# A change to a kernel

A Trainium2 kernel in raw Bass. Each change is traced through the code before it is run; then its result is given, and at the end why.

## The inputs

The reference program's inputs, by name, type and shape:

~~~text
x: float32 [2, 2048, 512]
ctx_1024: float32 [2, 128, 512]
mask_BxS2_ik0: int32 [2, 128]
g_xattn: float32 [1]
g_ffn: float32 [1]
L0_xattn_w_q: float32 [512, 512]
L0_xattn_w_kv: float32 [512, 1024]
L0_xattn_w_proj: float32 [512, 512]
L0_xattn_b_proj: float32 [512]
L0_xattn_g_x: float32 [512]
L0_xattn_b_x: float32 [512]
L0_xattn_g_kv: float32 [512]
L0_xattn_b_kv: float32 [512]
L0_ffn_ln_gamma: float32 [512]
L0_ffn_ln_beta: float32 [512]
L0_ffn_fc1_q: int32 [512, 2048]
L0_ffn_fc1_scales: float32 [4, 2048]
L0_ffn_fc1_bias: float32 [2048]
L0_ffn_fc2_q: int32 [2048, 512]
L0_ffn_fc2_scales: float32 [16, 512]
L0_ffn_fc2_bias: float32 [512]
~~~

## The kernel

This version passes the check below. Parts that the changes do not touch are left out, as marked.

~~~python
from contextlib import ExitStack
import numpy as np
import concourse.bass as bass
from concourse import mybir
F32 = mybir.dt.float32
F32R = mybir.dt.float32r
F16 = mybir.dt.float16
BF16 = mybir.dt.bfloat16
I32 = mybir.dt.int32
ALU = mybir.AluOpType
ACT = mybir.ActivationFunctionType
AX = mybir.AxisListType
P = 128
HEAD = 32
HG = P // HEAD
CHUNK = 512
EPS = 1e-5
FILL = -1e9
def after(eng, semaphore, count):
    if not isinstance(count, int) or count > 0:
        eng.wait_ge(semaphore, count)
def build(nc, x, ctx, mask, g_xattn, g_ffn, w_q, w_kv, w_proj, b_proj, g_x, b_x, g_kv, b_kv,
          ln_gamma, ln_beta, fc1_q, fc1_scales, fc1_bias, fc2_q, fc2_scales, fc2_bias, out):
    B, S, D = x.shape
    KEYS = ctx.shape[1]
    F = fc1_q.shape[1]
    KB = D // P
    FB = F // P
    TT = CHUNK // P
    NCHUNK = B * S // CHUNK
    SCALE = HEAD ** -0.5
    assert B == 2 and KEYS == P and KB == HG and FB % 4 == 0 and NCHUNK % 2 == 0
# ... lines 33 to 35 left out
    x1_dram = nc.dram_tensor("x1_dram", (B, S, D), F32, kind="Internal").ap()
# ... lines 37 to 40 left out
    def sems(scope, *names):
        return [scope.enter_context(nc.semaphore(n)) for n in names]
    with ExitStack() as whole:
        def sb(name, shape, dt, scope=whole):
            return scope.enter_context(nc.sbuf_tensor(name, shape, dt))
        ident = sb("ident", [P, P], F32)
        cols = sb("cols", [P, 6 * KB + FB], F32)
        gx_c, bx_c, gkv_c, bkv_c, lng_c, lnb_c = (cols[:, KB * n:KB * n + KB] for n in range(6))
        b1_c = cols[:, 6 * KB:6 * KB + FB]
        gates = sb("gates", [P, 2], F32)
        half_gate = sb("half_gate", [P, 1], F32)
# ... lines 52 to 58 stand in the diff
        xt_hi = [sb(f"xt_hi{n}", [P, KB, CHUNK], F32R) for n in range(2)]
        xt_lo = [sb(f"xt_lo{n}", [P, KB, CHUNK], F32R) for n in range(2)]
        stats, mean_var = sb("x_stats", [P, TT, 6], F32), sb("x_mean_var", [P, TT, 2], F32)
        ln_a, ln_r1, ln_b, ln_c, ln_r2, ln_s2, ln_r, u_scale = (
            sb(n, [P, TT], F32) for n in ("ln_a", "ln_r1", "ln_b", "ln_c", "ln_r2", "ln_s2", "ln_r", "u_scale"))
# ... lines 64 to 69 stand in the diff
                    ("s1_raw", [P, FB // GROUP, KB, GROUP * P], F32), ("q1_raw", [P, FB // GROUP, KB, GROUP * P], I32),
                    ("s2_raw", [P, FB, D], F32), ("q2_raw", [P, FB, D], I32)))
        def load_w1(eng, n):
            cols = slice(GROUP * P * n, GROUP * P * (n + 1))
            eng.dma_start(q1_raw[:, n, :, :], fc1_q.rearrange("(k p) f -> p k f", p=P)[:, :, cols]).then_inc(w1_loaded[n], 16)
            eng.dma_start(s1_raw[:, n, :, :], fc1_scales[:, cols].partition_broadcast(P)).then_inc(w1_loaded[n], 16)
        with ExitStack() as attn:
            def ab(name, shape, dt):
                return sb(name, shape, dt, attn)
            wq_hi = ab("wq_hi", [P, KB, D], F32R)
            wp_hi, wp_lo = ab("wp_hi", [P, KB, D], F32R), ab("wp_lo", [P, KB, D], F32R)
            v_parts = [ab(f"v{n}", [P, B, D], BF16) for n in range(3)]
            minus_row = ab("minus_row", [P, HG, KEYS], F32R)
            wq_lo = ab("wq_lo", [P, KB, D], F32R)
            k_hi, k_lo = (ab(n, [P, B, KB, HG, KEYS], F32R) for n in ("k_hi", "k_lo"))
            fill_col = ab("fill_col", [P, B], F32)
            ones16 = ab("ones16", [P, HEAD], BF16)
            bp_rows = ab("bp_rows", [P, D], F32)
# ... lines 88 to 90 left out
def split_product(nc, out, stationary, moving, blocks=None):
    n = len(stationary)
    for k in blocks or range(n):
        (s_hi, s_lo), (m_hi, m_lo) = stationary[k], moving[k]
        nc.tensor.matmul(out, s_hi, m_hi, start=(k == 0), stop=False)
        nc.tensor.matmul(out, s_hi, m_lo, start=False, stop=False)
        last = nc.tensor.matmul(out, s_lo, m_hi, start=False, stop=(k == n - 1))
# ... lines 98 to 104 stand in the diff
         "max_row", "ident", "expo", "gx_c", "bx_c", "gkv_c", "bkv_c", "x_chunks", "x_tiles", "x1_tiles", "ctx", "mask",
         "cols", "gates", "half_gate", "b2_rows"))
    B, D, KB, FB, TT, KEYS, NCHUNK, SCALE = (g(n) for n in ("B", "D", "KB", "FB", "TT", "KEYS", "NCHUNK", "SCALE"))
    (x_in, x_norm, xt_f, xt_hi, xt_lo, stats, mean_var, ln_a, ln_r1, ln_b, ln_c, ln_r2, ln_s2, ln_r, u_scale, lng_c, lnb_c,
     x1_chunks) = (g(n) for n in ("x_in", "x_norm", "xt_f", "xt_hi", "xt_lo", "stats", "mean_var", "ln_a", "ln_r1", "ln_b",
                                  "ln_c", "ln_r2", "ln_s2", "ln_r", "u_scale", "lng_c", "lnb_c", "x1_chunks"))
    vectors = [g(n) for n in ("g_x", "b_x", "g_kv", "b_kv", "ln_gamma", "ln_beta", "fc1_bias")]
    NV = 6 * KB + FB
    UNITS = NCHUNK * KB
# ... lines 114 to 117 left out
    with ExitStack() as scope:
        def sb(name, shape, dt):
            return scope.enter_context(nc.sbuf_tensor(name, shape, dt))
        def sem(name):
            return scope.enter_context(nc.semaphore(name))
        q_f = [sb(f"q_f{n}", [P, CHUNK], F32) for n in range(2)]
        q_hi = [sb(f"q_hi{n}", [P, CHUNK], F32R) for n in range(4)]
        q_lo = [sb(f"q_lo{n}", [P, CHUNK], F32R) for n in range(4)]
        maxima = [sb(f"maxima{n}", [P, TT, HG], F32) for n in range(2)]
        with ExitStack() as early:
            def tmp(name, shape, dt):
                return early.enter_context(nc.sbuf_tensor(name, shape, dt))
            vec_rows = tmp("vec_rows", [NV, P], F32)
            ctx_sb = tmp("ctx_sb", [P, B, D], F32)
            ctx_t = tmp("ctx_t", [P, KB, B * KEYS], F32)
            mask_rows = tmp("mask_rows", [P, B * KEYS], I32)
            mask_col = tmp("mask_col", [P, B], I32)
            wkv = tmp("wkv", [P, KB, 2 * D], F32)
            wq_raw, wp_raw = tmp("wq_raw", [P, KB, D], F32), tmp("wp_raw", [P, KB, D], F32)
            valid, masked = tmp("valid", [P, B * KEYS], F32), tmp("masked", [P, B * KEYS], F32)
# ... lines 138 to 141 left out
            v_rest = tmp("v_rest", [P, B, D], F32)
            minus_f = tmp("minus_f", [P, HG, KEYS], F32)
            ctx_bn, ctx_mv = tmp("c_stats", [P, B, 6], F32), tmp("c_mean_var", [P, B, 2], F32)
            k_full = tmp("k_full", [P, KB, B * KEYS], F32)
        p_f = [sb(f"p_f{n}", [P, CHUNK], F32) for n in range(HG)]
        p_hi = [sb(f"p_hi{n}", [P, CHUNK], F16) for n in range(HG)]
        p_lo = [sb(f"p_lo{n}", [P, CHUNK], F16) for n in range(HG)]
        inv_den = sb("inv_den", [P, CHUNK], F32)
        o_f = [sb(f"o_f{n}", [P, CHUNK], F32) for n in range(2)]
        o_hi = [sb(f"o_hi{n}", [P, KB, CHUNK], F32R) for n in range(2)]
        o_lo = [sb(f"o_lo{n}", [P, KB, CHUNK], F32R) for n in range(2)]
        x_res = [sb(f"x_res{n}", [P, D], F32) for n in range(2)]
        x1_out = [sb(f"x1_out{n}", [P, D], F32) for n in range(2)]
        def psum(name):
            return scope.enter_context(nc.psum_tensor(name, [P, 512], F32))
# ... lines 157 to 159 left out
        ps_qm = psum("ps_qm")
        ps_xp = psum("ps_xp")
        ps_ctx, ps_cols = ps_max, ps_o
        ps_k, ps_v = [ps_s[0], ps_s[1], ps_den, ps_max[0]], [ps_o, ps_den]
        (vec_loaded, ctx_loaded, mask_loaded, gate_loaded, wkv_loaded, wq_loaded, wp_loaded, bias_loaded, ident_ready,
         pool_step, dve_step, vec_t, cols_ready, tanh_ready, ctx_stats, ctx_rstd, ctx_normed, ctx_turned, ctx_t_ready,
         k_done, k_taken, k_zeroed, v_done, wq_hi_ready, wq_lo_ready, wp_hi_ready, wp_lo_ready, bias_scaled,
         fill_ready, k_hi_ready, k_lo_ready, v_first, v_rest_ready, v_second, v_ready, wp_scaled, minus_ready, setup_over) = (sem(n) for n in (
             "vec_loaded", "ctx_loaded", "mask_loaded", "gate_loaded", "wkv_loaded", "wq_loaded", "wp_loaded",
             "bias_loaded", "ident_ready", "pool_step", "dve_step", "vec_t", "cols_ready", "tanh_ready", "ctx_stats",
             "ctx_rstd", "ctx_normed", "ctx_turned", "ctx_t_ready", "k_done", "k_taken", "k_zeroed", "v_done",
             "wq_hi_ready", "wq_lo_ready", "wp_hi_ready", "wp_lo_ready", "bias_scaled", "fill_ready", "k_hi_ready",
# ... lines 172 to 178 stand in the diff
         proj_done, x1_ready, res_biased) = (sem(n) for n in (
             "stats_some", "stats_ready", "ln_step", "rstd_ready", "norm_ready", "xt_turned", "xt_f_ready",
             "xt_hi_ready", "xt_lo_ready", "q_done", "q_f_ready", "q_hi_ready", "q_lo_ready", "max_done",
             "max_taken", "max_turned", "max_row_ready", "s_done", "p_f_ready", "p_hi_ready", "p_lo_dve",
             "p_lo_pool", "pv_done", "den_inv", "o_f_ready", "o_hi_ready", "o_lo_ready", "proj_done", "x1_ready",
             "res_biased"))
        def real(i, k, n):
            return not isinstance(i, int) or 0 <= PER * i + k < n
# ... lines 187 to 190 left out
                step(0, k)
            with eng.Fori(1, LOOPS - 1) as i:
                for k in range(PER):
                    step(i, k)
            for k in range(LAST - PER * (LOOPS - 1)):
                step(LOOPS - 1, k)
        def load_vectors(eng, which):
# ... lines 198 to 203 stand in the diff
            def load_x(i, c):
                if real(i, KB * c, UNITS + KB):
                    n = 2 * i + c
                    source = x_chunks[c % 2, i + c // 2, :, :, :] if real(i, KB * c, UNITS) else x1_chunks[0, 0, :, :, :]
                    if not real(i, KB * c, UNITS):
                        for stored in x1_stored:
                            sp.wait_ge(stored, 16 * TT // 2)
                    sp.lower_val(source.offset * 4)
                    after(sp, norm_ready, TT * n)
                    sp.dma_start(x_in[:, :, :], source).then_inc(x_loaded, 16)
            def step(i, k):
                if isinstance(i, int) and PER * i + k == UNITS - 2:
                    sp.wait_ge(q_done, UNITS)
                    g("load_w1")(sp, 0)
# ... lines 218 to 220 left out
                if real(i, tile, UNITS):
                    c, t = tile // KB, tile % KB
                    source = x_tiles[c % 2, i + c // 2, t, :, :]
                    sp.lower_val(source.offset * 4)
                    after(sp, x1_ready, PER * i + tile - 1)
                    sp.dma_start(x_res[t % 2][:, :], source).then_inc(res_loaded[t % 2], 16)
                tile = k - 5
                if real(i, tile, UNITS):
                    c, t = tile // KB, tile % KB
                    target = x1_tiles[c % 2, i + c // 2, t, :, :]
                    sp.lower_val(target.offset * 4)
                    after(sp, x1_ready, PER * i + tile + 1)
                    sp.dma_start(target, x1_out[t % 2][:, :]).then_inc(x1_stored[t % 2], 16)
            def load_context():
                sp.dma_start(ctx_sb[:, :, :], ctx.rearrange("b p d -> p b d")).then_inc(ctx_loaded, 16)
                load_vectors(sp, range(0, 5))
            def load_weights():
                sp.dma_start(wkv[:, :, :], g("w_kv").rearrange("(k p) n -> p k n", p=P)).then_inc(wkv_loaded, 16)
                sp.dma_start(wq_raw[:, :, :], g("w_q").rearrange("(k p) n -> p k n", p=P)).then_inc(wq_loaded, 16)
                sp.dma_start(wp_raw[:, :, :], g("w_proj").rearrange("(k p) n -> p k n", p=P)).then_inc(wp_loaded, 16)
# ... lines 241 to 248 stand in the diff
                v, c, m = PER * i + k, (k // KB) % 2, k % KB
                if 0 in blocks:
                    after(pe, xt_hi_ready, KB * (2 * i + k // KB + 1))
                    after(pe, xt_lo_ready, KB * (2 * i + k // KB + 1))
                    after(pe, q_f_ready, v)
                    after(pe, max_row_ready, v - 1)
                block = slice(m * P, (m + 1) * P)
                last = split_product(nc, ps_qm[:, :], [(wq_hi[:, n, block], wq_lo[:, n, block]) for n in range(KB)],
# ... lines 257 to 259 left out
            def scores_for_max(i, k, tiles):
                v, b, m = PER * i + k, (k // KB) % 2, k % KB
                after(pe, q_hi_ready, v + 1)
                for t in tiles:
                    after(pe, max_taken, TT * v + t - 1)
                    nc.tensor.matmul(ps_max[t % 2][:, :], q_hi[k % 4][:, t * P:(t + 1) * P],
                                     k_hi[:, b, m, :, :].rearrange("p j n -> p (j n)"),
                                     start=True, stop=True).then_inc(max_done, 1)
            def turn_maxima(i, k):
# ... lines 269 to 272 left out
                for t in range(TT):
                    last = nc.tensor.transpose(ps_qm[0:HG, t * P:(t + 1) * P], maxima[k % 2][:, t, :], ident[:, :])
                last.then_inc(max_turned, 1)
            def scores(i, k, j):
# ... lines 277 to 280 left out
                after(pe, p_hi_ready, HG * v + j - 1)
                to = ps_s[j % 2][:, :]
                nc.tensor.matmul(to, k_hi[:, b, m, j, :], q_hi[k % 4][:, :], start=True, stop=False)
                nc.tensor.matmul(to, k_hi[:, b, m, j, :], q_lo[k % 4][:, :], start=False, stop=False)
                nc.tensor.matmul(to, k_lo[:, b, m, j, :], q_hi[k % 4][:, :], start=False, stop=False)
                nc.tensor.matmul(to, minus_row[:, j, :], max_row[k % 2][:, :], start=False, stop=True).then_inc(s_done, 1)
            def weighted_values(i, k):
                v, b, m = PER * i + k, (k // KB) % 2, k % KB
                after(pe, p_hi_ready, HG * (v + 1))
                after(pe, p_lo_dve, (HG - 1) * (v + 1))
# ... lines 291 to 293 left out
                for n, (part, probs) in enumerate(terms):
                    for j in range(HG):
                        h = HG * m + j
                        nc.tensor.matmul(ps_o[HEAD * j:HEAD * (j + 1), :], part[:, b, h * HEAD:(h + 1) * HEAD], probs[j][:, :],
                                         start=(n == 0), stop=(n == len(terms) - 1))
                for n, probs in enumerate((p_hi, p_lo)):
                    for j in range(HG):
                        last = nc.tensor.matmul(ps_den[HEAD * j:HEAD * (j + 1), :], ones16[:, :], probs[j][:, :],
                                                start=(n == 0), stop=(n == 1))
                last.then_inc(pv_done, 1)
            def turn_x(i, k):
# ... lines 305 to 307 left out
                after(pe, x1_ready, job - AHEAD - 5)
                for t in range(TT):
                    last = nc.tensor.transpose(ps_xp[:, t * P:(t + 1) * P], x_norm[:, t, n * P:(n + 1) * P], ident[:, :])
                last.then_inc(xt_turned, 1)
            def project(i, k, blocks):
                tile, c, t = PER * i + k, (k // KB) % 2, k % KB
                chunk = 2 * i + k // KB
# ... lines 315 to 325 stand in the diff
            def step(i, k):
                first, second = range(KB // 2), range(KB // 2, KB)
                if real(i, k + 1, UNITS):
                    scores_for_max(i, k + 1, (0, 1))
                if real(i, k + 2, UNITS):
                    queries(i, k + 2, first)
                if real(i, k + 1, UNITS):
# ... lines 333 to 351 left out
            def turn_context():
# ... lines 353 to 356 left out
                for k in range(KB):
                    if k >= 2:
                        pe.wait_ge(ctx_t_ready, k - 1)
                    for b in range(B):
                        last = nc.tensor.transpose(ps_ctx[k % 2][:, b * KEYS:(b + 1) * KEYS], ctx_sb[:, b, k * P:(k + 1) * P],
# ... lines 362 to 364 left out
            def keys(m):
                pe.wait_ge(wkv_loaded, 16)
                for k in range(KB):
                    last = nc.tensor.matmul(ps_k[m][:, 0:B * KEYS], wkv[:, k, m * P:(m + 1) * P], ctx_t[:, k, :],
# ... lines 369 to 375 left out
            def values():
                pe.wait_ge(cols_ready, 1)
                for b in range(B):
                    if b == 1:
                        pe.wait_ge(k_taken, 3)
                    for k in range(KB):
                        last = nc.tensor.matmul(ps_v[b][:, :], ctx_t[:, k, b * KEYS:(b + 1) * KEYS], wkv[:, k, D:2 * D],
                                                start=(k == 0), stop=(k == KB - 1))
                    last.then_inc(v_done, 1)
            def first_maxima():
                pe.wait_ge(k_hi_ready, 1)
            def first_scores():
                pe.wait_ge(k_lo_ready, 1)
                pe.wait_ge(minus_ready, 1)
            def first_values():
# ... lines 391 to 403 stand in the diff
                v = PER * i + k
                after(act, q_done, v + 1)
                after(act, q_hi_ready, v - 1)
                after(act, q_lo_ready, v - 1)
                nc.scalar.activation(q_f[k % 2][:, :], ps_qm[:, :], ACT.Identity, scale=SCALE).then_inc(q_f_ready, 1)
            def probabilities(i, k, j):
                v, b = PER * i + k, (k // KB) % 2
                if isinstance(i, int) and v == 0 and j == 0:
                    act.wait_ge(fill_ready, 1)
                    act.wait_ge(setup_over, 2)
                after(act, s_done, HG * v + j + 1)
                if j == HG - 1:
                    after(act, p_lo_pool, v)
                else:
                    after(act, p_lo_dve, (HG - 1) * (v - 1) + j + 1)
# ... lines 419 to 421 left out
            def take_x(i, k):
# ... lines 423 to 427 left out
                nc.scalar.activation(xt_f[n % 2][:, :], ps_xp[:, :], ACT.Identity, bias=shift[:, n:n + 1],
                                     scale=gain[:, n:n + 1]).then_inc(xt_f_ready, 1)
            def take_maxima(i, k):
                v = PER * i + k
                after(act, max_turned, v + 1)
                after(act, s_done, HG * (v - 1))
                nc.scalar.copy(max_row[k % 2][0:HG, :], ps_qm[0:HG, :]).then_inc(max_row_ready, 1)
            def outputs_hi(i, k):
# ... lines 436 to 438 left out
                nc.scalar.copy(o_hi[c][:, m, :], o_f[k % 2][:, :]).then_inc(o_hi_ready, 1)
            def step(i, k):
# ... lines 441 to 446 left out
                if real(i, k, UNITS):
                    for j in range(HG):
# ... lines 449 to 451 left out
            def small_loads():
# ... lines 453 to 461 left out
                nc.scalar.mul(half_gate[:, :], gates[:, 1:2], 0.5).then_inc(tanh_ready, 1)
                act.wait_ge(cols_ready, 1)
                for k in range(KB):
                    act.wait_ge(ctx_turned, k + 1)
                    nc.scalar.activation(ctx_t[:, k, :], ps_ctx[k % 2][:, 0:B * KEYS], ACT.Identity,
                                         bias=bkv_c[:, k:k + 1], scale=gkv_c[:, k:k + 1]).then_inc(ctx_t_ready, 1)
            def query_weights():
                act.wait_ge(wq_loaded, 16)
                nc.scalar.copy(wq_hi[:, :, :], wq_raw[:, :, :]).then_inc(wq_hi_ready, 1)
            def projection_weights():
# ... lines 472 to 475 left out
                nc.scalar.copy(wp_hi[:, :, :], wp_raw[:, :, :]).then_inc(wp_hi_ready, 1)
                act.wait_ge(bias_loaded, 32)
                nc.scalar.activation(bp_rows[:, :], bp_rows[:, :], ACT.Identity, scale=gates[:, 0:1]).then_inc(bias_scaled, 1)
                nc.scalar.activation(b2_rows[:, :], b2_rows[:, :], ACT.Identity, scale=half_gate[:, :])
            def values_first_part():
                for b in range(B):
                    act.wait_ge(v_done, b + 1)
                    nc.scalar.copy(v_parts[0][:, b, :], ps_v[b][:, :]).then_inc(v_first, 1)
            def values_second_part():
# ... lines 485 to 492 stand in the diff
                v = PER * i + k
                after(dve, q_f_ready, v + 1)
                after(dve, s_done, HG * (v - 3))
                nc.vector.tensor_copy(q_hi[k % 4][:, :], q_f[k % 2][:, :]).then_inc(q_hi_ready, 1)
            def take_max(i, k):
                v = PER * i + k
                after(dve, max_turned, v - 1)
                for t in range(TT):
                    after(dve, max_done, TT * v + t + 1)
                    nc.vector.reduce_max(maxima[k % 2][:, t, :], ps_max[t % 2][:, :].rearrange("p (j n) -> p j n", j=HG),
# ... lines 503 to 514 left out
            def probabilities_lo(i, k, j):
                v = PER * i + k
                if isinstance(i, int) and v == 0 and j == 0:
                    dve.wait_ge(setup_over, 2)
                after(dve, p_f_ready, HG * v + j + 1)
                after(dve, p_hi_ready, HG * v + j + 1)
                nc.vector.tensor_tensor(p_lo[j][:, :], p_f[j][:, :], p_hi[j][:, :], ALU.subtract).then_inc(p_lo_dve, 1)
            def x_hi(i, k):
                c, n, chunk = k // KB, k % KB, 2 * i + k // KB
                after(dve, xt_f_ready, PER * i + k + 1)
                after(dve, q_done, KB * (chunk - 1))
                nc.vector.tensor_copy(xt_hi[c % 2][:, n, :], xt_f[n % 2][:, :]).then_inc(xt_hi_ready, 1)
            def add_residual(i, k):
                tile = PER * i + k
                after(dve, proj_done, tile + 1)
# ... lines 530 to 536 stand in the diff
                chunk = 2 * i + c
                after(dve, x_loaded, 16 * (chunk + 1))
                for t in range(TT):
                    nc.vector.bn_stats(stats[:, t, :], x_in[:, t, :]).then_inc(stats_some, 1)
                after(dve, rstd_ready, chunk)
                after(dve, stats_some, TT * (chunk + 1))
                nc.vector.memset(pause[:, :], 0.0)
# ... lines 544 to 583 left out
            def context_rows():
                nc.vector.memset(k_hi[:, :, :, :, :].bitcast(F32), 0.0)
# ... lines 586 to 609 left out
            def key_parts():
                dve.wait_ge(wq_hi_ready, 1)
                half = slice(0, KB // 2)
                nc.vector.tensor_tensor(wq_lo[:, half, :], wq_raw[:, half, :], wq_hi[:, half, :].bitcast(F32),
                                        ALU.subtract).then_inc(wq_lo_ready, 1)
                for m in range(KB):
                    dve.wait_ge(k_done, m + 1)
                    last = nc.vector.tensor_tensor(k_full[:, m, :], ps_k[m][:, 0:B * KEYS], valid[:, :], ALU.mult)
                    last.then_inc(k_taken, 1)
            def key_means():
                dve.wait_ge(k_taken, KB)
                link(nc.vector.reduce_sum(k_sum[:, :, :], k_full[:, :, :].rearrange("p m (b k) -> p m b k", b=B), AX.X))
                for b in range(B):
                    last = nc.vector.tensor_scalar(k_mean[:, :, b], k_sum[:, :, b], inv_divisor[:, b:b + 1], None, ALU.mult)
                link(last)
                for m in range(KB):
                    for b in range(B):
                        keys = slice(b * KEYS, (b + 1) * KEYS)
                        last = nc.vector.scalar_tensor_tensor(
# ... lines 629 to 639 stand in the diff
                dve.wait_ge(k_zeroed, 1)
                for j in range(HG):
                    at = slice(HEAD * j, HEAD * (j + 1))
# ... lines 643 to 651 stand in the diff
                    nc.vector.tensor_tensor(v_rest[:, b, :], ps_v[b][:, :], v_parts[0][:, b, :], ALU.subtract).then_inc(v_rest_ready, 1)
                for b in range(B):
                    dve.wait_ge(v_second, b + 1)
                    last = nc.vector.tensor_tensor(v_parts[2][:, b, :], v_rest[:, b, :], v_parts[1][:, b, :], ALU.subtract)
# ... lines 656 to 662 stand in the diff
                v = PER * i + k
                after(pool, q_hi_ready, v + 1)
                after(pool, s_done, HG * (v - 3))
                nc.gpsimd.tensor_tensor(q_lo[k % 4][:, :], q_f[k % 2][:, :], q_hi[k % 4][:, :].bitcast(F32),
                                        ALU.subtract).then_inc(q_lo_ready, 1)
            def bias_residual(i, k):
                tile = PER * i + k
                after(pool, res_loaded[k % 2], 8 * (tile - k % 2) + 16)
                nc.gpsimd.tensor_tensor(x_res[k % 2][:, :], x_res[k % 2][:, :], bp_rows[:, :], ALU.add).then_inc(res_biased, 1)
            def outputs_lo(i, k):
# ... lines 673 to 675 left out
                nc.gpsimd.tensor_tensor(o_lo[c][:, m, :], o_f[k % 2][:, :], o_hi[c][:, m, :].bitcast(F32),
# ... lines 677 to 683 left out
            def probabilities_lo(i, k, j):
                v = PER * i + k
                if isinstance(i, int) and v == 0:
                    pool.wait_ge(setup_over, 2)
                after(pool, p_f_ready, HG * v + j + 1)
                after(pool, p_hi_ready, HG * v + j + 1)
                nc.gpsimd.tensor_tensor(p_lo[j][:, :], p_f[j][:, :], p_hi[j][:, :], ALU.subtract).then_inc(p_lo_pool, 1)
            def row_scales(i, c):
# ... lines 692 to 697 left out
                nc.gpsimd.tensor_tensor(ln_a[:, :], var, eps[:, :], ALU.add).then_inc(ln_step, 1)
# ... lines 699 to 705 left out
                nc.gpsimd.tensor_tensor(ln_a[:, :], ln_c[:, :], eps[:, :], ALU.add).then_inc(ln_step, 1)
# ... lines 707 to 715 left out
            def step(i, k):
# ... lines 717 to 724 left out
                if real(i, k, UNITS):
                    probabilities_lo(i, k, HG - 1)
# ... lines 727 to 733 left out
            def constants():
# ... lines 735 to 739 left out
                nc.gpsimd.memset(eps[:, :], EPS)
# ... lines 741 to 743 left out
                link(nc.gpsimd.tensor_scalar(var_eps[:, :], ctx_mv[:, :, 1], EPS, None, ALU.add))
                nc.gpsimd.tensor_tensor(ctx_r[:, :], var_eps[:, :], expo[:, 0, 0:B], ALU.pow).then_inc(ctx_rstd, 1)
            def maxima_constants():
# ... lines 747 to 749 left out
                link(nc.gpsimd.affine_select(out=minus_f[:, :, :], in_=minus_f[:, :, :], compare_op=ALU.not_equal,
                                             fill=-1.0, base=0, pattern=[[-1, HG], [0, KEYS]], channel_multiplier=1))
# ... lines 752 to 757 left out
            def projection_weights_lo():
                pool.wait_ge(wp_hi_ready, 1)
                for k in range(KB):
                    last = nc.gpsimd.tensor_tensor(wp_lo[:, k, :], wp_raw[:, k, :], wp_hi[:, k, :].bitcast(F32), ALU.subtract)
                last.then_inc(wp_lo_ready, 1)
                nc.gpsimd.memset(pool_pause[:, :], 0.0).then_inc(setup_over, 1)
            def first_outputs():
                pool.wait_ge(bias_scaled, 1)
                pool.wait_ge(k_lo_ready, B)
            every_step(pool, step, {-8: constants, -6: maxima_constants, -4: query_weights_lo, -1: projection_weights_lo,
# ... lines 768 to 774 stand in the diff
         "fc2_q", "fc2_scales", "s1_raw", "q1_raw", "s2_raw", "q2_raw", "load_w1", "w1_loaded", "w2_loaded"))
    x1_norm, ht_f, ht_hi, ht_lo = (g(n) for n in ("x_norm", "xt_f", "xt_hi", "xt_lo"))
    stats, mean_var, ln_a, ln_r1, ln_b, ln_c, ln_r2, ln_s2, ln_r, u_scale = (
        g(n) for n in ("stats", "mean_var", "ln_a", "ln_r1", "ln_b", "ln_c", "ln_r2", "ln_s2", "ln_r", "u_scale"))
    D, KB, FB, TT, NCHUNK, GROUP = (g(n) for n in ("D", "KB", "FB", "TT", "NCHUNK", "GROUP"))
    LAG = 2
    PER = 2 * FB
    STEPS = NCHUNK * FB
    LOOPS = STEPS // PER
    with ExitStack() as scope:
        def sb(name, shape, dt):
            return scope.enter_context(nc.sbuf_tensor(name, shape, dt))
        def sem(name):
            return scope.enter_context(nc.semaphore(name))
# ... lines 789 to 798 stand in the diff
        ps_h = [psum("ps_h0"), psum("ps_h1")]
        ps_z = [psum(f"ps_z{t}") for t in range(TT)]
        x1_loaded = [sem("x1_loaded0"), sem("x1_loaded1")]
        out_stored = [sem("out_stored0"), sem("out_stored1")]
        (stats_some, stats_ready, ln_step, scales_ready, norm_ready, sum_ready, base_ready, h_turned, h_f_ready,
         h_hi_ready, h_lo_ready, y_done, y_f_ready, y_hi_ready, y_lo_ready, z_used, out_ready, w_ready, w_hi_ready,
         w1_ready, w2_ready) = (
            sem(n) for n in ("f_stats_some", "f_stats_ready", "f_ln_step", "f_scales_ready", "f_norm_ready",
# ... lines 807 to 817 left out
        def real(i, k):
            return not isinstance(i, int) or 0 <= PER * i + k < STEPS
# ... lines 820 to 822 left out
        w_steps = {}
        for n in range(PIECES):
            w_steps[2 * n - 3 if n else -2] = (0, n)
            w_steps[2 * n] = (1, n)
        w_order = [w_steps[k] for k in sorted(w_steps)]
        def w_parts(w, n):
            at = w_order.index((w, n))
            if w == 0:
                first = 2 * n % GROUP * P
                parts = [a[:, 2 * n // GROUP, :, first:first + 2 * P] for a in (w1_hi, w1_lo, s1_raw, q1_raw)]
                whole = w_f[at % 2][:, :].rearrange("p (k c) -> p k c", k=KB)
            else:
                parts = [a[:, 2 * n:2 * (n + 1), :] for a in (w2_hi, w2_lo, s2_raw, q2_raw)]
                whole = w_f[at % 2][:, :].rearrange("p (f d) -> p f d", f=2)
            return (*parts, whole, at)
        block = scope.enter_context(nc.Block())
        @block.sync
        def _(sp):
            def load_w2(n):
                blocks = slice(GROUP * n, GROUP * (n + 1))
                sp.dma_start(q2_raw[:, blocks, :], fc2_q.rearrange("(f p) d -> p f d", p=P)[:, blocks, :])\
                    .then_inc(w2_loaded[n], 16)
                sp.dma_start(s2_raw[:, blocks, :], fc2_scales[blocks, :].partition_broadcast(P)).then_inc(w2_loaded[n], 16)
            def step(i, k):
                c, f = k // FB, k % FB
                if isinstance(i, int) and i == 0 and k == -2:
                    for n in range(FB // GROUP):
                        if n > 0:
                            load_w1(sp, n)
# ... lines 852 to 857 stand in the diff
                    sp.dma_start(x1[(c + 1) % 2][:, :, :], source)\
                        .then_inc(x1_loaded[(c + 1) % 2], 16)
                if f == EVACUATE and real(i, FB * (c - 1)):
                    chunk = 2 * i + c - 1
                    target = out_chunks[(c - 1) % 2, i + (c - 1) // 2, :, :, :]
                    sp.lower_val(target.offset * 4)
                    after(sp, out_ready, TT * (chunk + 1))
                    sp.dma_start(target, x1[(c - 1) % 2][:, :, :]).then_inc(out_stored[(c - 1) % 2], 16)
            every_step(sp, step)
            for s in out_stored:
                sp.wait_ge(s, 16 * (NCHUNK // 2))
        @block.tensor
        def _(pe):
            def hidden(i, k):
                s, c, f = PER * i + k, (k // FB) % 2, k % FB
                if isinstance(i, int) and i == 0 and k < FB:
# ... lines 874 to 878 left out
                cols = slice(f % GROUP * P, (f % GROUP + 1) * P)
                split_product(nc, ps_y[f % 2][:, :], [(w1_hi[:, f // GROUP, n, cols], w1_lo[:, f // GROUP, n, cols]) for n in range(KB)],
                              [(ht_hi[c][:, n, :], ht_lo[c][:, n, :]) for n in range(KB)]).then_inc(y_done, 1)
            def sums(i, k):
                s, f = PER * i + k, k % FB
                if isinstance(i, int) and i == 0 and k < FB:
# ... lines 885 to 887 left out
                for t in range(TT):
                    if f == 0:
                        after(pe, out_ready, TT * (2 * i + k // FB - 1) + t + 1)
                    tokens = slice(t * P, (t + 1) * P)
                    hi, lo = y_hi[f % 4][:, tokens], y_lo[f % 4][:, tokens]
# ... lines 893 to 913 left out
        @block.scalar
        def _(act):
            def weights_hi(w, n):
                hi, lo, scales, integers, whole, at = w_parts(w, n)
                after(act, w_ready, at + 1)
                if w == 0:
                    nc.scalar.copy(hi, whole).then_inc(w_hi_ready, 1)
# ... lines 921 to 934 stand in the diff
                    after(act, h_turned, job + 1)
                    after(act, h_hi_ready, job - 1)
# ... lines 937 to 947 stand in the diff
                after(dve, y_hi_ready, s + 1)
                nc.vector.tensor_tensor(y_lo[f % 4][:, :], y_f[f % 2][:, :], y_hi[f % 4][:, :].bitcast(F32),
                                        ALU.subtract).then_inc(y_lo_ready, 1)
            def split_h(i, c, n):
                chunk = 2 * i + c
                after(dve, h_f_ready, KB * (chunk - 1) + n + 1)
                after(dve, y_done, FB * (chunk - 1))
# ... lines 955 to 958 left out
            def take_sums(i, c):
# ... lines 960 to 962 left out
                for t in range(TT):
                    out_t = x1[c % 2][:, t, :]
                    nc.vector.tensor_tensor(out_t, ps_z[t][:, :], out_t, ALU.add).then_inc(out_ready, 1)
            def weights(w, n):
                hi, lo, scales, integers, whole, at = w_parts(w, n)
                after(dve, (w1_loaded, w2_loaded)[w][2 * n // GROUP], 32)
                after(dve, (w1_ready, w2_ready)[w_order[at - 2][0]], w_order[at - 2][1] + 1 if at >= 2 else 0)
                nc.vector.scalar_tensor_tensor(out=whole, in0=integers, scalar=-128.0, in1=scales,
                                               op0=ALU.add, op1=ALU.mult).then_inc(w_ready, 1)
                after(dve, w_hi_ready, at + 1)
                if w == 0:
                    nc.vector.tensor_tensor(lo, whole, hi.bitcast(F32), ALU.subtract).then_inc(w1_ready, 1)
                else:
                    nc.vector.scalar_tensor_tensor(out=lo, in0=whole, scalar=half_gate[:, :], in1=hi.bitcast(F32),
# ... lines 977 to 988 stand in the diff
                if f == STATS:
                    after(dve, x1_loaded[b], 16 * (i + (c + 1) // 2 + b))
                    after(dve, stats_ready, chunk - 1)
                    for t in range(TT):
                        nc.vector.bn_stats(stats[:, t, :], x1[b][:, t, :]).then_inc(stats_some, 1)
                    after(dve, scales_ready, chunk - 1)
                    after(dve, stats_some, TT * chunk)
                    nc.vector.memset(pause[:, :], 0.0)
# ... lines 997 to 1008 left out
                if f == BASE:
                    for t in range(TT):
                        after(dve, norm_ready, TT * (chunk - 1) + t + 1)
                        nc.vector.scalar_tensor_tensor(out=x1[b][:, t, :], in0=x1_norm[:, t, :], scalar=u_scale[:, t:t + 1],
                                                       in1=x1[b][:, t, :], op0=ALU.mult, op1=ALU.add).then_inc(sum_ready, 1)
            every_step(dve, step)
        @block.gpsimd
        def _(pool):
            def step(i, k):
# ... lines 1018 to 1021 left out
                if f == SCALES:
# ... lines 1023 to 1027 left out
                    nc.gpsimd.tensor_tensor(ln_a[:, :], var, eps[:, :], ALU.add).then_inc(ln_step, 1)
# ... lines 1029 to 1035 left out
                    nc.gpsimd.tensor_tensor(ln_a[:, :], ln_c[:, :], eps[:, :], ALU.add).then_inc(ln_step, 1)
# ... lines 1037 to 1042 left out
                if f == BASE:
                    for t in range(TT):
                        after(pool, sum_ready, TT * chunk + t + 1)
                        nc.gpsimd.tensor_tensor(x1[b][:, t, :], x1[b][:, t, :], b2_rows[:, :], ALU.add).then_inc(base_ready, 1)
# ... lines 1047 to 1064 left out
~~~

## The check

Each version is built for the chip and then run in the instruction-level simulator with its race detector on. The run must end, and the outputs must be finite and agree with the reference within bounds. A version can fail by a data race, a semaphore race, a deadlock, NaN or inf, wrong values, a read of memory that it has not written, or a refusal by the build. The simulator fills memory that was never written with NaN and refuses most reads of bytes that still belong to an earlier tile. The race detector takes semaphore waits and drains, with what follows from them, as order. Queue order serves between TensorE's matmuls and transposes, except in the row-tile case below; on another engine it does not order a compute instruction's write after an earlier compute instruction's read, whatever the distance. It also counts as data races, when nothing orders them, two engines on one PSUM bank and 32-partition quadrant, reads included; two matmuls from different row tiles of one tiling mode into one bank and quadrant; and two Pool instructions in which different Q7 cores both read or both write the same 16 partitions, the cores being counted from each operand's start partition. A wait on an engine's compute instruction covers its earlier compute instructions. Most reads of SBUF or PSUM bytes last written under another tensor's name are refused, padding included.

## Change 1, to the kernel above

~~~diff
--- before.py
+++ after.py
@@ -52,7 +52,7 @@
         expo = sb("expo", [P, 2, TT], F32)
         eps = sb("eps", [P, TT], F32)
         pause = sb("pause", [P, 1], F32)
-        pool_pause = sb("pool_pause", [P, 1], F32)
+        pool_pause, act_pause = sb("pool_pause", [P, 1], F32), sb("act_pause", [P, 1], F32)
         b2_rows = sb("b2_rows", [P, D], F32)
         x_in, x_norm = sb("x_in", [P, TT, D], F32), sb("x_norm", [P, TT, D], F32)
         xt_f = [sb(f"xt_f{n}", [P, CHUNK], F32) for n in range(2)]
@@ -64,6 +64,7 @@
         GROUP = 4
         w1_loaded, w2_loaded = ([whole.enter_context(nc.semaphore(f"w{w}_loaded{n}")) for n in range(FB // GROUP)]
                                 for w in (1, 2))
+        x1_stored = [whole.enter_context(nc.semaphore(f"x1_stored{n}")) for n in range(2)]
         with ExitStack() as raw:
             s1_raw, q1_raw, s2_raw, q2_raw = (
                 raw.enter_context(nc.sbuf_tensor(name, shape, dt)) for name, shape, dt in (
@@ -98,7 +99,7 @@
     return last
 def attention(nc, env):
     g = env.get
-    eps, pause, pool_pause = g("eps"), g("pause"), g("pool_pause")
+    eps, pause, pool_pause, x1_stored = g("eps"), g("pause"), g("pool_pause"), g("x1_stored")
     (wq_hi, wq_lo, wp_hi, wp_lo, k_hi, k_lo, v_parts, fill_col, minus_row, ones16, bp_rows, max_row, ident, expo,
      gx_c, bx_c, gkv_c, bkv_c, x_chunks, x_tiles, x1_tiles, ctx, mask, cols, gates, half_gate, b2_rows) = (g(n) for n in (
          "wq_hi", "wq_lo", "wp_hi", "wp_lo", "k_hi", "k_lo", "v_parts", "fill_col", "minus_row", "ones16", "bp_rows",
@@ -172,7 +173,6 @@
              "k_lo_ready", "v_first", "v_rest_ready", "v_second", "v_ready", "wp_scaled", "minus_ready", "setup_over"))
         x_loaded = sem("x_loaded")
         res_loaded = [sem("res_loaded0"), sem("res_loaded1")]
-        x1_stored = [sem("x1_stored0"), sem("x1_stored1")]
         (stats_some, stats_ready, ln_step, rstd_ready, norm_ready, xt_turned, xt_f_ready, xt_hi_ready, xt_lo_ready,
          q_done, q_f_ready, q_hi_ready, q_lo_ready, max_done, max_taken, max_turned, max_row_ready, s_done,
          p_f_ready, p_hi_ready, p_lo_dve, p_lo_pool, pv_done, den_inv, o_f_ready, o_hi_ready, o_lo_ready,
@@ -198,6 +198,8 @@
             for n in which:
                 v, at = vectors[n], n * KB
                 eng.dma_start(vec_rows[at:at + v.shape[0] // P, :], v.rearrange("(n p) -> n p", p=P)).then_inc(vec_loaded, 16)
+        def proj_bank(i, k):
+            return ps_qm if not real(i, k + KB, UNITS) and k % 2 else ps_xp
         block = scope.enter_context(nc.Block())
         @block.sync
         def _(sp):
@@ -241,8 +243,6 @@
                 sp.dma_start(bp_rows[:, :], g("b_proj").partition_broadcast(P)).then_inc(bias_loaded, 16)
                 sp.dma_start(b2_rows[:, :], g("fc2_bias").partition_broadcast(P)).then_inc(bias_loaded, 16)
             every_step(sp, step, {-8: load_context, -7: load_weights})
-            for s in x1_stored:
-                sp.wait_ge(s, 16 * UNITS // 2)
         @block.tensor
         def _(pe):
             def queries(i, k, blocks):
@@ -315,11 +315,11 @@
                 if 0 in blocks:
                     after(pe, o_hi_ready, KB * (chunk + 1))
                     after(pe, o_lo_ready, KB * (chunk + 1))
-                    after(pe, x1_ready, tile)
+                    after(pe, x1_ready, tile if real(i, k + KB - 1, UNITS) else tile - 1)
                     turned = tile + 5 + AHEAD + 1
                     after(pe, xt_f_ready, min(turned, UNITS + KB) if isinstance(i, int) else turned)
                 tokens = slice(t * P, (t + 1) * P)
-                last = split_product(nc, ps_xp[:, :], [(o_hi[c][:, n, tokens], o_lo[c][:, n, tokens]) for n in range(KB)],
+                last = split_product(nc, proj_bank(i, k)[:, :], [(o_hi[c][:, n, tokens], o_lo[c][:, n, tokens]) for n in range(KB)],
                                      [(wp_hi[:, n, :], wp_lo[:, n, :]) for n in range(KB)], blocks)
                 if KB - 1 in blocks:
                     last.then_inc(proj_done, 1)
@@ -391,13 +391,14 @@
                 pe.wait_ge(v_ready, 1)
             def second_keys():
                 pe.wait_ge(k_hi_ready, B)
+            def second_keys_lo():
                 pe.wait_ge(k_lo_ready, B)
             def first_projection():
                 pe.wait_ge(wp_hi_ready, 1)
                 pe.wait_ge(wp_lo_ready, 1)
             every_step(pe, step, {-8: turn_context, -4: lambda: keys(0), -3: lambda: [keys(m) for m in (1, 2)],
                                   -2: first_queries, -1: first_maxima, 0: first_scores, 1: first_values,
-                                  3: second_keys, 5: first_projection})
+                                  3: second_keys, 4: second_keys_lo, 5: first_projection})
         @block.scalar
         def _(act):
             def take_queries(i, k):
@@ -485,8 +486,14 @@
                 for b in range(B):
                     act.wait_ge(v_rest_ready, b + 1)
                     nc.scalar.copy(v_parts[1][:, b, :], v_rest[:, b, :]).then_inc(v_second, 1)
+            def second_keys_hi():
+                act.wait_ge(k_hi_ready, 1)
+                for j in range(HG):
+                    at = slice(HEAD * j, HEAD * (j + 1))
+                    last = nc.scalar.copy(k_hi[at, 1, :, j, :], k_full[at, :, KEYS:2 * KEYS])
+                last.then_inc(k_hi_ready, 1)
             every_step(act, step, {-8: small_loads, -4: query_weights, -2: projection_weights, -1: values_first_part,
-                                   0: values_second_part})
+                                   0: values_second_part, 1: second_keys_hi})
         @block.vector
         def _(dve):
             def queries_hi(i, k):
@@ -530,7 +537,7 @@
                 after(dve, res_biased, tile + 1)
                 if real(i, k - 2, UNITS):
                     after(dve, x1_stored[k % 2], 8 * (tile - k % 2))
-                nc.vector.tensor_tensor(x1_out[k % 2][:, :], ps_xp[:, :], x_res[k % 2][:, :], ALU.add).then_inc(x1_ready, 1)
+                nc.vector.tensor_tensor(x1_out[k % 2][:, :], proj_bank(i, k)[:, :], x_res[k % 2][:, :], ALU.add).then_inc(x1_ready, 1)
             def row_stats(i, c):
                 if not real(i, KB * c, UNITS + KB):
                     return
@@ -629,11 +636,9 @@
                             out=k_full[:, m, keys], in0=masked[:, keys], scalar=k_mean[:, m, b:b + 1],
                             in1=k_full[:, m, keys], op0=ALU.mult, op1=ALU.add)
                 link(last)
-                keys_hi(0)
-            def keys_hi(b):
                 for j in range(HG):
                     at = slice(HEAD * j, HEAD * (j + 1))
-                    last = nc.vector.tensor_copy(k_hi[at, b, :, j, :], k_full[at, :, b * KEYS:(b + 1) * KEYS])
+                    last = nc.vector.tensor_copy(k_hi[at, 0, :, j, :], k_full[at, :, 0:KEYS])
                 last.then_inc(k_hi_ready, 1)
             def keys_lo(b):
                 dve.wait_ge(k_hi_ready, b + 1)
@@ -643,9 +648,6 @@
                     last = nc.vector.tensor_tensor(k_lo[at, b, :, j, :], k_full[at, :, b * KEYS:(b + 1) * KEYS],
                                                    k_hi[at, b, :, j, :].bitcast(F32), ALU.subtract)
                 last.then_inc(k_lo_ready, 1)
-            def second_keys():
-                keys_hi(1)
-                keys_lo(1)
             def value_parts():
                 for b in range(B):
                     dve.wait_ge(v_first, b + 1)
@@ -656,7 +658,7 @@
                 last.then_inc(v_ready, 1)
                 nc.vector.memset(pause[:, :], 0.0).then_inc(setup_over, 1)
             every_step(dve, step, {-8: context_rows, -7: masks, -3: key_parts, -2: key_means, -1: lambda: keys_lo(0),
-                                   0: value_parts, 2: second_keys})
+                                   0: value_parts, 3: lambda: keys_lo(1)})
         @block.gpsimd
         def _(pool):
             def queries_lo(i, k):
@@ -768,7 +770,7 @@
                               4: first_outputs})
 def feed_forward(nc, env):
     g = env.get
-    eps, pause = g("eps"), g("pause")
+    eps, pause, act_pause = g("eps"), g("pause"), g("act_pause")
     (gates, half_gate, expo, b2_rows, ident, lng_c, lnb_c, b1_c, x1_chunks, out_chunks, fc2_q, fc2_scales, s1_raw, q1_raw,
      s2_raw, q2_raw, load_w1, w1_loaded, w2_loaded) = (g(n) for n in (
          "gates", "half_gate", "expo", "b2_rows", "ident", "lng_c", "lnb_c", "b1_c", "x1_chunks", "out_chunks",
@@ -789,10 +791,10 @@
         w1_hi, w1_lo = (sb(n, [P, FB // GROUP, KB, GROUP * P], F32R) for n in ("w1_hi", "w1_lo"))
         w2_hi, w2_lo = sb("w2_hi", [P, FB, D], F32R), sb("w2_lo", [P, FB, D], F32R)
         x1 = [g("x_in"), sb("x1_1", [P, TT, D], F32)]
+        w_f = [sb(f"w_f{n}", [P, 2 * D], F32) for n in range(2)]
         y_f = [sb(f"y_f{n}", [P, CHUNK], F32) for n in range(2)]
         y_hi = [sb(f"y_hi{n}", [P, CHUNK], F32R) for n in range(4)]
         y_lo = [sb(f"y_lo{n}", [P, CHUNK], F32R) for n in range(4)]
-        w_f = [sb(f"w_f{n}", [P, 2 * D], F32) for n in range(2)]
         def psum(name):
             return scope.enter_context(nc.psum_tensor(name, [P, 512], F32))
         ps_y = [psum("ps_y0"), psum("ps_y1")]
@@ -852,6 +854,9 @@
                         load_w2(n)
                 if f == LOAD and real(i, FB * (c + 1)):
                     chunk = 2 * i + c + 1
+                    if isinstance(i, int) and i == 0 and c == 0:
+                        for stored in g("x1_stored"):
+                            sp.wait_ge(stored, 16 * TT * NCHUNK // 2)
                     source = x1_chunks[(c + 1) % 2, i + (c + 1) // 2, :, :, :]
                     sp.lower_val(source.offset * 4)
                     after(sp, out_stored[(c + 1) % 2], 16 * (i + (c + 1) // 2))
@@ -921,14 +926,14 @@
                 else:
                     nc.scalar.activation(hi, whole, ACT.Identity, scale=half_gate[:, :]).then_inc(w_hi_ready, 1)
             def step(i, k):
-                if isinstance(i, int) and i == 0 and k in w_steps:
-                    weights_hi(*w_steps[k])
                 if real(i, k):
                     s, f = PER * i + k, k % FB
                     after(act, y_done, s + 1)
                     after(act, y_hi_ready, s - 1)
                     after(act, y_lo_ready, s - 1)
                     nc.scalar.activation(y_f[f % 2][:, :], ps_y[f % 2][:, :], ACT.Silu, bias=b1_c[:, f:f + 1]).then_inc(y_f_ready, 1)
+                if isinstance(i, int) and i == 0 and k in w_steps:
+                    weights_hi(*w_steps[k])
                 if TURN <= k % FB < TURN + KB and real(i, FB * (k // FB + 1)):
                     n = k % FB - TURN
                     job = KB * (2 * i + k // FB) + n
@@ -937,11 +942,15 @@
                     after(act, h_lo_ready, job - 1)
                     nc.scalar.activation(ht_f[n % 2][:, :], ps_h[n % 2][:, :], ACT.Identity, bias=lnb_c[:, n:n + 1],
                                          scale=lng_c[:, n:n + 1]).then_inc(h_f_ready, 1)
+            nc.scalar.activation(act_pause[:, :], half_gate[:, :], ACT.Silu)
             every_step(act, step)
         @block.vector
         def _(dve):
             def split_hidden(i, k):
                 s, f = PER * i + k, k % FB
+                if isinstance(i, int) and s == 0:
+                    for stored in g("x1_stored"):
+                        dve.wait_ge(stored, 16 * TT * NCHUNK // 2)
                 after(dve, y_f_ready, s + 1)
                 after(dve, z_used, s - 3)
                 nc.vector.tensor_copy(y_hi[f % 4][:, :], y_f[f % 2][:, :]).then_inc(y_hi_ready, 1)
@@ -977,12 +986,12 @@
                                                    op0=ALU.mult, op1=ALU.subtract).then_inc(w2_ready, 1)
             def step(i, k):
                 c, f = k // FB, k % FB
-                if isinstance(i, int) and i == 0 and k in w_steps:
-                    weights(*w_steps[k])
                 if f == EVACUATE and real(i, FB * (c - 1)):
                     take_sums(i, c - 1)
                 if real(i, k):
                     split_hidden(i, k)
+                if isinstance(i, int) and i == 0 and k in w_steps:
+                    weights(*w_steps[k])
                 if not real(i, FB * (c + 1)):
                     return
                 chunk, b = 2 * i + c + 1, (c + 1) % 2
~~~

### Trace

1. Hunks, in order.
- `act_pause` [P,1] joins the outer SBUF scope.
- `x1_stored` (two semaphores) moves from attention to the outer scope, and attention fetches it through `g`.
- New `proj_bank`: `ps_qm` for odd tiles among the last KB, else `ps_xp`.
- SP's closing waits on `x1_stored` leave attention.
- `project` waits `tile - 1` instead of `tile` near the end and writes `proj_bank`; `add_residual` reads it.
- PE setup is split: `k_hi_ready` at 3, `k_lo_ready` at 4.
- ACT writes `k_hi` for b=1 (setup 1); DVE keeps b=0 and does `keys_lo(1)` at 3 instead of both at 2.
- Feed-forward: `w_f` is allocated before `y_f`; SP and DVE gain `x1_stored` waits; ACT gains a Silu into `act_pause`; ACT and DVE do weight pieces after the hidden work of a step.

2. Layout. The `raw` scope closes before `attn` opens, so the raw tensors, the attention tensors and the feed-forward tensors start at one base. KB=4 and D=512. SP's `sp.wait_ge(q_done, UNITS)` before `load_w1(sp, 0)` fits FB=16: `s1_raw[:, 0]` lies on `wq_hi` at 0, and `q1_raw` starts at 32 KiB, where `wq_lo` starts (8+8+8+6+2 = 32). Then w1 and w2 hi/lo fill 0-128 KiB exactly over the raw tensors, and `x1_1` is 128-136. After the change `w_f` is 136-144, `y_f` 144-148, `y_hi` 148-156, `y_lo` 156-164.

3. Where is `x1_out`? Attention constants reach `bp_rows` at about 74 KiB. `max_row` is probably in left-out lines 88 to 90 (4 KiB). Then q tensors 20, `p_f` 8, `p_hi` 4, `p_lo` 4, `inv_den` 2, `o_f` 4, `o_hi` 16, `o_lo` 16, `x_res` 4. `x1_out` is near 156.2-160.2, or 152.2-156.2 if `max_row` lies elsewhere. Both ranges are inside `y_hi`/`y_lo`. Before the change the first would have been under `w_f`, which explains that move.

4. Can a store still be reading `x1_out` when feed-forward writes there? The writers of `y_hi` and `y_lo` are DVE instructions in `split_hidden`, and its first trip has `dve.wait_ge(stored, 16 * TT * NCHUNK // 2)` for both semaphores. TT = KB, so UNITS = TT*NCHUNK; each semaphore receives UNITS/2 stores of 16, exactly that total. The early writes, `w_f` at steps -2 and -1 and ACT's `y_f`, lie in 136-148, on `o_lo`. PE's last reads of it precede `proj_done` = UNITS, for which DVE's last `add_residual` waited; ACT's `y_f` comes behind `y_done`, behind DVE's weights. The same DVE wait also orders DVE's own last read of `x_res` before its `y_hi` write: the store waited on `x1_ready` for that add. Closed.

5. SP's feed-forward loads no longer follow the stores' completion. They land at 8-128 KiB, below `x1_out`. Their old readers are finished once `x1_ready` reaches UNITS, and SP waits for this with `after(sp, x1_ready, PER * i + tile + 1)` on its last store. The load of `x1_1` from DRAM comes after the new waits at i = 0, c = 0, so chunk 1 is stored first; later loads follow in SP's order. The Trainium skill's DMA page says the full completion count is what shows landed data, and the full total is used. Chunk 0 was loaded inside attention after `16 * TT // 2` on each semaphore, unchanged.

6. `x1_stored` now outlives attention, so its pending increments cannot fall on a reused semaphore. The Silu reads `half_gate`, written by ACT and already read by ACT's `b2_rows` activation; `act_pause` is only written. The env construction is left out; it supplies `load_w1` and `w1_loaded` from the same function's names.

7. Projection banks. The last tiles are UNITS-4 (xp), UNITS-3 (qm), UNITS-2 (xp), UNITS-1 (qm). With LOOPS·8 = UNITS these have i = LOOPS-1, k = 4..7, in the unrolled tail on PE and DVE alike, so both pick one bank. For symbolic i, `real` is True: `ps_xp` and the old wait.

8. Is `ps_qm` free at tile UNITS-3? Its last users are the queries and the turned maxima of unit UNITS-1, read by ACT in `take_maxima`. `project` waits `o_hi_ready` ≥ KB·NCHUNK = UNITS, an ACT increment later in ACT's order than that read (the outputs need scores, which use `max_row`). Closed.
Reduced counts: tile UNITS-2 waits `x1_ready` ≥ UNITS-3, which covers the add of UNITS-4 from `ps_xp`. Tile UNITS-1 waits ≥ UNITS-2, which covers UNITS-3 in `ps_qm`. Tile UNITS-4 still waits for all before it, since `real(i, k + 3)` holds there. PE writing one bank while DVE reads the other is no collision by the skill's PSUM page, which counts bank and quadrant.
`turn_x` also uses `ps_xp`, but its `after(pe, x1_ready, job - AHEAD - 5)` demands every tile before the same step's, and `project` still waits on `xt_f_ready`.

9. The k split. ACT waits `k_hi_ready` ≥ 1, incremented by DVE's last b=0 copy, after the final `k_full` writes and the `k_hi` memset; a wait covers earlier DVE instructions. ACT's operands share partitions 32j..32j+31, and an F32R output by `nc.scalar.copy` is already the form of `wq_hi`. Can a wait for 2 be met otherwise? ACT increments only after seeing 1, so 1 is always DVE's and 2 ACT's. `keys_lo(1)` waits b+1 = 2.

10. `k_full` is in `early`, whose memory is reused. From `early`'s start its offset is about 49.6-53.6 KiB (left-out lines 138 to 141 add a little), under `o_lo1` (46-54). Pool's `first_outputs` at step 4 has `pool.wait_ge(k_lo_ready, B)`, met only after DVE's `keys_lo(1)`, itself after ACT's copies. Both reads are therefore ordered before that reuse.

11. Consumers: `scores_for_max(i, k + 1, ...)` at step 3 is unit 4, the first b=1 unit, and `second_keys` at 3 waits 2. `k_lo` is read only in `scores`, step 4 for unit 4 (as `first_scores` sits at 0), and `second_keys_lo` sits at 4. Cycle? PE step 3 needs ACT setup 1, which needs PE step 0; PE step 4 needs DVE setup 3, which needs steps up to 2 and ACT setup 1. No wait points forward.

12. Reordered weights. `w_steps` puts w1 piece n at step 2n-3 (0 at -2) and w2 piece n at 2n. DVE step 1 now does `split_hidden(1)` before piece (0,2). It needs hidden 1, hence piece (0,0), finished at -2. Middle: piece (0,4) at step 5 needs hidden 5, piece (0,2), step 1. Last: (1,7) at step 14 needs hidden 14, piece (0,7), step 11. `z_used` s-3 at step 14 needs sums 10, piece (1,5), step 10. Sums 14 run LAG later. ACT has the matching order: its activation, then `weights_hi`, which waits for DVE's `w_ready` issued before DVE waits `w_hi_ready`. ACT's `y_hi_ready` s-1 concerns an earlier DVE step. No cycle, and the two `w_f` slots keep their waits.

13. No fault stands. The riskiest new access is DVE's first write of `y_hi`/`y_lo` over `x1_out` with stores in flight; the `x1_stored` wait in `split_hidden` closes it. The remaining doubt is the left-out layout lines. The forecast is a pass.

Verdict before the run: it passes the check (chance of passing: 84 in 100).

### Result

The version passed the check.

## Why change 1 passed

A near version failed with a data race:

~~~text
RaceCondition: Single-core race (core 0)
WRITE(w_f0) without proper synchronization with prior op READ(x1_out0) that updates x1_stored0 to 256, but this WRITE only waited on x1_stored0 >= 240. The prior op is SDMA packets on HWDGE queue of SP (qSPDynamicHW) engines 0,1,2,3,4,5,6,7,8,9,10,11,12,13,14,15 (#84 on engine 0).
Prior Instruction I-257 :  SP DMACopy wait:S[x1_ready]>=31 out=[dt.float32@x1_dram_set+1966080:[[512, 128], [1, 512]]] in=[dt.float32@x1_out0_set:[[512, 128], [1, 512]]] queue=qSPDynamicHW mode=Copy oob_is_err=True cce_op=AluOpType.bypass single_packet=False ant_dge_precooked=True  update:S[x1_stored0]+=16
[cut]
~~~

From that version to this one:

~~~diff
--- before.py
+++ after.py
@@ -792,8 +792,8 @@
         w2_hi, w2_lo = sb("w2_hi", [P, FB, D], F32R), sb("w2_lo", [P, FB, D], F32R)
         x1 = [g("x_in"), sb("x1_1", [P, TT, D], F32)]
+        w_f = [sb(f"w_f{n}", [P, 2 * D], F32) for n in range(2)]
         y_f = [sb(f"y_f{n}", [P, CHUNK], F32) for n in range(2)]
         y_hi = [sb(f"y_hi{n}", [P, CHUNK], F32R) for n in range(4)]
         y_lo = [sb(f"y_lo{n}", [P, CHUNK], F32R) for n in range(4)]
-        w_f = [sb(f"w_f{n}", [P, 2 * D], F32) for n in range(2)]
         def psum(name):
             return scope.enter_context(nc.psum_tensor(name, [P, 512], F32))
@@ -949,4 +949,7 @@
             def split_hidden(i, k):
                 s, f = PER * i + k, k % FB
+                if isinstance(i, int) and s == 0:
+                    for stored in g("x1_stored"):
+                        dve.wait_ge(stored, 16 * TT * NCHUNK // 2)
                 after(dve, y_f_ready, s + 1)
                 after(dve, z_used, s - 3)
~~~

The change drops the waits on `x1_stored` that ended attention's SP program, so the last stores of `x1_out` can still be in flight when feed-forward starts. `sb("x1_out...")` shares addresses with feed-forward tensors, since both scopes reuse the same space. What must hold is that no feed-forward write reaches those bytes before both semaphores are full.

In the near version `w_f` stood after `y_lo`, and its write raced with a store: the message names WRITE(w_f0) against READ(x1_out0), with `x1_stored0` waited to 240 where the store brings it to 256. The 240 fits DVE's own earlier `after(dve, x1_stored[k % 2], 8 * (tile - k % 2))` at tile 30 with 32 tiles: 8 * 30 = 240.

This version moves `w_f` ahead of `y_f`, so the early weight pieces write elsewhere, and `y_hi`/`y_lo` take the higher addresses. Their writes come from `split_hidden`, whose first trip now has `dve.wait_ge(stored, 16 * TT * NCHUNK // 2)`: 16 * 4 * 8 / 2 = 256 on each semaphore. The rule comes from the message: a wait that stops short of the DMA's full count does not order its read; a wait for the full count does. In the kernel before the change, SP's `sp.wait_ge(s, 16 * UNITS // 2)` inside attention's block protected the place.

On a chip. No chip run of this version is shown, and a pass in the simulator leaves that open.

The trace in hindsight. The forecast was right. Steps 3 and 4 decided it: they put `x1_out` under `y_hi`/`y_lo` and found the wait in `split_hidden`. Step 3's addresses rest partly on left-out lines (`max_row`, a guess). The message confirms the overlap with the old place of `w_f`; the pass settles that the new place and the moved bytes are ordered in the simulator. Step 10's offset also rests on left-out lines, and steps 8 and 9's orders were not contradicted by the run.

To carry over. When a closing wait on stores is moved out of one phase into the next, find which later tensors share bytes with the stores' source, and check that the first writer of each waits for the full store count, set-up writes before the main loop included.
